# A change to a kernel

A Trainium2 kernel in Tile. Each change is traced through the code before it is run; then its result is given, and at the end why.

## The inputs

From the reference program:

~~~python
kernel_name = 'mk_seq_postln_d1_jaxref_r4_8a79c0'
~~~

The reference program's inputs, by name, type and shape:

~~~text
L0_attn_hidden_states: float32 [8, 1024, 256]
L0_attn_w_in: float32 [1024, 256]
L0_attn_w_conv: float32 [512, 1, 4]
L0_attn_w_xproj: float32 [96, 512]
L0_attn_w_dt: float32 [512, 64]
L0_attn_b_dt: float32 [512]
L0_attn_A_log: float32 [512, 16]
L0_attn_D: float32 [512]
L0_attn_w_out: float32 [256, 512]
L0_ffn_W_qkv: float32 [256, 768]
L0_ffn_b_qkv: float32 [768]
L0_ffn_W_gate: float32 [256, 8]
L0_ffn_b_gate: float32 [8]
L0_ffn_W_experts: float32 [8, 256, 256]
L0_ffn_b_experts: float32 [8, 256]
~~~

## The kernel

This version passes the check below. Parts that the changes do not touch are left out, as marked.

~~~python
from contextlib import ExitStack
import concourse.bass as bass
import concourse.tile as tile
from concourse import mybir
from concourse._compat import with_exitstack
from concourse.masks import make_identity
F32 = mybir.dt.float32
F32R = mybir.dt.float32r
AF = mybir.ActivationFunctionType
ALU = mybir.AluOpType
AX = mybir.AxisListType
PSUM = bass.MemoryType.PSUM
DRAM = bass.MemoryType.DRAM
P = 128
H = 256
DIN = 512
NS = 16
R = 64
KC = 4
CH = DIN // P
HK = H // P
LT = 512
NH = 16
HD = 16
NE = 8
EPS = 1e-5
def step(gen):
    if gen is not None:
        next(gen, None)
def drain(gen):
# ... lines 31 to 36 stand in the diff
    w_gate, b_gate, w_exp, b_exp, acc, x2T,
):
    nc = tc.nc
    NB, L, _ = x.shape
    NSTEP = L // LT
    TT = LT // P
    NM, NR, ND = 4, 4, 32
    ORDER = (0, 2, 1, 3)
# ... lines 45 to 68 stand in the diff
    nc.sync.dma_start(wx[:, :, 0 : R + NS], wxr[:, :, 0 : R + NS])
    nc.sync.dma_start(wx[:, :, R + 32 : R + 48], wxr[:, :, R + NS : R + 2 * NS])
    wd = wp.tile([R, DIN], F32, name="wd")
    nc.sync.dma_start(wd, w_dt)
    bd = wp.tile([P, CH], F32, name="bd")
    nc.sync.dma_start(bd, b_dt)
    dd = wp.tile([P, CH], F32, name="dd")
    nc.sync.dma_start(dd, d_skip)
    am = wp.tile([P, CH, 4, NR], F32, name="am")
# ... lines 78 to 98 stand in the diff
    nc.sync.dma_start(bg, b_gate.unsqueeze(0))
    one = wp.tile([1, P], F32, name="one")
    nc.gpsimd.memset(one, 1.0)
    be = wp.tile([NE, H], F32, name="be")
    nc.sync.dma_start(be, b_exp)
    we = wp.tile([P, HK, NE, H], F32, name="we")
    lower = wp.tile([P, NE, NE], F32, name="lower")
    nc.gpsimd.memset(lower, 1.0)
    nc.gpsimd.affine_select(
        out=lower, in_=lower, compare_op=ALU.is_gt, fill=0.0, base=0,
# ... lines 109 to 377 stand in the diff
        i, c, g, o = place(k)
        t = quads[k] = p5.tile([P, NR, LT], F32, tag="dz", name=f"dz_{k}")
        full = [P, NR, LT]
        if g < 2:
            nc.vector.tensor_mul(t, o["ex", c][:, :, 1, :], quads.pop(("b", k)).unsqueeze(1).to_broadcast(full))
        else:
            nc.gpsimd.tensor_mul(t, o["ex", c][:, :, 1, :], o["bt", g].unsqueeze(1).to_broadcast(full))
    def times_c(k):
        i, c, g, o = place(k)
        t = quads[k]
        nc.gpsimd.tensor_mul(t, t, o["ct", g].unsqueeze(1).to_broadcast([P, NR, LT]))
    def sum_states(k):
# ... lines 390 to 396 stand in the diff
                y[ND * r : ND * r + ND, :], sl, t[:, r, :], start=False, stop=True, skip_group_check=True
            )
    def gate(k):
        i, c, g, o = place(k)
        if g == ORDER[-1]:
# ... lines 402 to 426 stand in the diff
                load_bc(i, ORDER[3])
            for r in range(NR):
                if k < K:
                    _, c, g, _ = place(k)
                    da, t = quads.pop((k, r)), quads[k]
                    nc.vector.tensor_tensor_scan(
                        t[:, r, :], da, t[:, r, :],
                        0.0 if steps[i][1] == 0 else state[:, c, g, r : r + 1], ALU.mult, ALU.add,
                    )
                    exp(NR * k + r + 2)
                if r == 0 and 0 <= k - 2 < K:
                    sum_states(k - 2)
                if r == 1:
# ... lines 440 to 471 stand in the diff
    NB = len(acc_in)
    S = acc_in[0].shape[0]
    NT = S // P
    QB = 512
    NQ = S // QB
    TQ = QB // P
    NP = NH // 2
    HC = P // HD
    KS = 4 * HD
    RING = 3
    LEAD = 24
    TILES = 2 * NT
    PIECES = 24
    VW = HD + 1
    wp = ctx.enter_context(tc.tile_pool(name="a_w", bufs=1))
    p1 = ctx.enter_context(tc.tile_pool(name="a_1", bufs=1))
    p2 = ctx.enter_context(tc.tile_pool(name="a_2", bufs=2))
    p3 = ctx.enter_context(tc.tile_pool(name="a_3", bufs=3))
    p5 = ctx.enter_context(tc.tile_pool(name="a_5", bufs=5))
    ps_s = ctx.enter_context(tc.tile_pool(name="a_pss", bufs=3, space=PSUM))
    ps_a = ctx.enter_context(tc.tile_pool(name="a_psa", bufs=1, space=PSUM))
    ps_m = ctx.enter_context(tc.tile_pool(name="a_psm", bufs=1, space=PSUM))
    dp = ctx.enter_context(tc.tile_pool(name="a_dram", bufs=2, space=DRAM))
    wr = wp.tile([P, HK, 3 * H], F32, name="wr")
    nc.sync.dma_start(wr, w_qkv.rearrange("(k p) f -> p k f", p=P))
    bqk = wp.tile([P, 2, H // P], F32, name="bqk")
    nc.sync.dma_start(bqk, b_qk)
    bv = wp.tile([P, H], F32, name="bv")
    nc.sync.dma_start(bv, b_v.partition_broadcast(P))
    half = wp.tile([P, NT], F32, name="ahalf")
    nc.gpsimd.memset(half, -0.5)
    vaug = []
    for i in range(2):
        t = wp.tile([P, NT, NH * VW + 32 - VW], F32, name=f"vaug{i}")
        nc.gpsimd.memset(t, 1.0)
        vaug.append(t)
    qmx, kmx, qst, kst = [], [], [], []
    for i in range(RING):
        qmx.append(wp.tile([P, S], F32R, name=f"qmx{i}"))
        kmx.append(wp.tile([P, S], F32R, name=f"kmx{i}"))
        qst.append(wp.tile([KS + 2, 2, S], F32R, name=f"qst{i}"))
        t = wp.tile([KS + 2, 2, S], F32R, name=f"kst{i}")
        nc.gpsimd.memset(t[KS : KS + 2].bitcast(F32), 1.0)
        kst.append(t)
    def prep(b, o):
        acc = p2.tile([P, NT, H], F32, tag="acc", name=f"acc_{b}")
        nc.sync.dma_start(acc, acc_in[b].rearrange("(t p) h -> p t h", p=P))
        o["acc"] = acc
        xT = p2.tile([P, HK, S], F32, tag="xT", name=f"axT_{b}")
        nc.sync.dma_start(xT, x2T[b])
        yield
        yield
        o["d"] = []
        for c in range(H // P):
            d = dp.tile([2, P, 2, 2, S], F32, tag=f"qk{c}", name=f"qk_{b}_{c}")
            o["d"].append(d)
            for a in range(2):
                for q in range(NQ):
                    pq = ps_m.tile([P, QB], F32, tag="mm", name=f"pq_{b}_{c}_{a}_{q}")
                    for k in range(HK):
                        nc.tensor.matmul(
                            pq, wr[:, k, a * H + c * P : a * H + (c + 1) * P], xT[:, k, q * QB : (q + 1) * QB],
                            start=(k == 0), stop=(k == HK - 1),
                        )
                    hl = p3.tile([P, 2, QB], F32R, tag="hl", name=f"hl_{b}_{c}_{a}_{q}")
                    nc.scalar.activation(hl[:, 0, :], pq, AF.Identity, bias=bqk[:, a, c : c + 1])
                    nc.vector.scalar_tensor_tensor(
                        hl[:, 1, :], pq, bqk[:, a, c : c + 1], hl[:, 0, :].bitcast(F32), ALU.add, ALU.subtract
                    )
                    for i in range(2):
                        dst = d[a, :, :, i, :] if a == 0 else d[a, :, i, :, :]
                        nc.sync.dma_start(dst[:, :, q * QB : (q + 1) * QB], hl.bitcast(F32))
                    yield
        va = vaug[b % 2]
        o["v"] = va
        for t2 in range(NT // 2):
            pv = ps_m.tile([P, 2, H], F32, tag="mm", name=f"pv_{b}_{t2}")
            for j in range(2):
                t = 2 * t2 + j
                for k in range(HK):
                    nc.tensor.matmul(
                        pv[:, j, :], xT[:, k, t * P : (t + 1) * P], wr[:, k, 2 * H :],
                        start=(k == 0), stop=(k == HK - 1),
                    )
            for j in range(2):
                nc.vector.tensor_add(
                    va[:, 2 * t2 + j, 0 : NH * VW].rearrange("p (h d) -> p h d", d=VW)[:, :, 0:HD],
                    pv[:, j, :].rearrange("p (h d) -> p h d", d=HD), bv.rearrange("p (h d) -> p h d", d=HD),
                )
            yield
    pairs = [(b, p) for b in range(NB) for p in range(NP)]
    work = [{} for _ in range(NB)]
    def rows_of(i, a):
        b, p = pairs[i]
        c, r = divmod(2 * p, HC)
        return work[b]["d"][c][a, HD * r : HD * r + 2 * HD].rearrange("d i j s -> (d i j) s")
    def load_max(i):
        if i < len(pairs):
            for a, t in ((0, qmx[i % RING]), (1, kmx[i % RING])):
                nc.sync.dma_start(t.bitcast(F32), rows_of(i, a))
    def load_pair(i):
        if i < len(pairs):
# ... lines 574 to 576 left out
    def maxima():
        def insert(i, mn):
            pt = ps_m.tile([P, P], F32, tag="mm", name=f"pm_{i}")
            nc.tensor.transpose(pt[:TILES, :], mn, ident)
            mr = p2.tile([TILES, 2, P], F32R, tag="mr", name=f"mr_{i}")
            nc.scalar.copy(mr[:, 0, :], pt[:TILES, :])
            nc.vector.tensor_sub(mr[:, 1, :], pt[:TILES, :], mr[:, 0, :].bitcast(F32))
# ... lines 584 to 590 left out
        for i, (b, p) in enumerate(pairs):
            qt_, kt_ = qmx[i % RING], kmx[i % RING]
            mh = p2.tile([P, 2, NT, NQ], F32, tag="mh", name=f"mh_{b}_{p}")
            for t in range(NT):
                for kh in range(NQ):
                    s = ps_s.tile([P, 2, QB], F32, tag="s", name=f"sm_{b}_{p}_{t}_{kh}")
                    for hh in range(2):
                        rows = slice(KS * hh, KS * hh + KS)
# ... lines 599 to 602 left out
                    nc.vector.tensor_reduce(mh[:, :, t, kh], s, AX.X, ALU.max)
# ... lines 604 to 606 left out
            mn = p2.tile([P, TILES], F32, tag="mn", name=f"mn_{b}_{p}")
            nc.vector.tensor_reduce(mn.rearrange("p (h t) -> p h t", h=2), mh, AX.X, ALU.max, negate=True)
# ... lines 609 to 613 left out
    def score(n):
        i, m = divmod(n, TILES)
        kt, hh = divmod(m, 2)
        qt_, kt_ = qst[i % RING], kst[i % RING]
        s = ps_s.tile([P, S], F32, tag="s", name=f"sc_{i}_{kt}_{hh}")
        for q in range(NQ):
            cols = slice(q * QB, (q + 1) * QB)
            nc.tensor.matmul(s[:, cols], kt_[:, hh, kt * P : (kt + 1) * P], qt_[:, hh, cols], start=True, stop=True)
        e = live[n] = p5.tile([P, S], F32, tag="es", name=f"es_{i}_{kt}_{hh}")
        nc.scalar.activation(e, s, AF.Exp, scale=HD**-0.5)
        if m == TILES - 1:
            load_pair(i + RING)
    def weigh(n):
        i, m = divmod(n, TILES)
        kt = m // 2
        b, p = pairs[i]
        va = work[b]["v"]
        if kt == 0:
            live["av"] = ps_a.tile([P, QB], F32, tag="av", name=f"av_{i}")
        av = live["av"]
        es = [live.pop(n), live.pop(n + 1)]
# ... lines 635 to 641 left out
        if kt == NT - 1:
            avs = live["avs"] = p2.tile([P, QB], F32, tag="avs", name=f"avs_{i}")
            nc.scalar.copy(avs, av)
    def collect(i):
        b, p = pairs[i]
        avs, acc = live.pop("avs"), work[b]["acc"]
        pt = ps_m.tile([P, TQ, NQ, 2, 32], F32, tag="mm", name=f"pa_{i}")
        for t in range(TQ):
            nc.tensor.transpose(
                pt[:, t].rearrange("p q h s -> p (q h s)"), avs[:, t * P : (t + 1) * P], ident
            )
        rc = p2.tile([P, TQ, NQ, 2, 1], F32, tag="rc", name=f"rc_{i}")
        nc.vector.reciprocal(rc, pt[:, :, :, :, HD : HD + 1])
        ot = p2.tile([P, NQ, TQ, 2, HD], F32, tag="ot", name=f"ot_{i}")
        for q in range(NQ):
            nc.vector.tensor_mul(
                ot[:, q], pt[:, :, q, :, 0:HD], rc[:, :, q].to_broadcast([P, TQ, 2, HD])
            )
        dst = acc[:, :, 2 * HD * p : 2 * HD * (p + 1)]
        nc.gpsimd.tensor_add(dst, dst, ot.rearrange("p q t h d -> p (q t) (h d)"))
    def normalize(b):
        acc = work[b]["acc"]
        mv = p2.tile([P, NT, 2], F32, tag="ln_mv", name=f"mv_a{b}")
        for t in range(NT):
            st = p2.tile([P, 6], F32, tag="ln_st", name=f"st_a{b}_{t}")
            nc.vector.bn_stats(st, acc[:, t, :])
            nc.vector.bn_aggr(mv[:, t, :], st)
            if t % 2:
                yield
        ve = p2.tile([P, NT], F32, tag="ln_ve", name=f"ve_a{b}")
        nc.vector.tensor_scalar_add(ve, mv[:, :, 1], EPS)
        rs = p2.tile([P, NT], F32, tag="ln_rs", name=f"rs_a{b}")
        nc.gpsimd.tensor_tensor(rs, ve, half, ALU.pow)
        yield
        yield
        for t in range(NT):
            nc.vector.tensor_scalar(
                acc[:, t, :], acc[:, t, :], mv[:, t, 0:1], rs[:, t : t + 1], ALU.subtract, ALU.mult
            )
            if t % 2:
                yield
        nc.sync.dma_start(out[b].rearrange("(t p) h -> p t h", p=P), acc)
    drain(prep(0, work[0]))
    for i in range(RING):
        load_max(i)
        load_pair(i)
    ALL = TILES * len(pairs)
    PER = TILES * NP
    eng = mybir.EngineType
    with tc.manual_schedule(engines={eng.PE, eng.Activation, eng.DVE, eng.Pool}):
        mx = maxima()
        for _ in range(LEAD):
            step(mx)
        gens, due = [], 0.0
        for n in range(ALL + 7):
            b, m = divmod(n, PER)
            if m == 8 and b + 1 < NB:
                gens.append(prep(b + 1, work[b + 1]))
            if m == PER - LEAD - 2:
                while gens:
                    drain(gens.pop(0))
            due += PIECES / (PER - LEAD - 12)
            step(mx)
            if n % 2 == 0 and 0 <= n - 4 < ALL:
                weigh(n - 4)
            if n < ALL:
                score(n)
            done = (n - 6) // TILES - 1
            if (n - 6) % TILES == 0 and 0 <= done < len(pairs):
                collect(done)
                if done % NP == NP - 1:
                    gens.insert(0, normalize(done // NP))
            elif gens and due >= 1.0:
                due = min(due - 1.0, 1.0)
                if next(gens[0], gens) is gens:
                    gens.pop(0)
        while gens:
            drain(gens.pop(0))
@with_exitstack
def tile_kernel(
    ctx: ExitStack, tc, x, w_in, w_conv, w_x, w_dt, b_dt, a_log, d_skip, w_out, sel, rep,
    w_qkv, b_qk, b_v, w_gate, b_gate, w_exp, b_exp, out,
):
    nc = tc.nc
    cpool = ctx.enter_context(tc.tile_pool(name="const", bufs=1))
    dpool = ctx.enter_context(tc.tile_pool(name="x2", bufs=1, space=DRAM))
    ident = cpool.tile([P, P], F32, name="ident")
    make_identity(nc, ident)
    NB, L, _ = x.shape
    acc = [dpool.tile([L, H], F32, tag=f"acc_{b}", name=f"acc_d{b}") for b in range(NB)]
    x2T = [dpool.tile([P, HK, L], F32, tag=f"x2T_{b}", name=f"x2T_d{b}") for b in range(NB)]
    scan_moe_layer(
        tc, ident, x, w_in, w_conv, w_x, w_dt, b_dt, a_log, d_skip, w_out, sel, rep,
        w_gate, b_gate, w_exp, b_exp, acc, x2T,
    )
    attention_layer(tc, ident, acc, x2T, w_qkv, b_qk, b_v, out)
def kernel(**inputs):
    import numpy as np
    import concourse.bacc as bacc
    from concourse.bass_utils import run_bass_kernel_spmd
    i = {k.removeprefix("L0_attn_").removeprefix("L0_ffn_"): np.asarray(v) for k, v in inputs.items()}
    b_qkv = i["b_qkv"]
# ... lines 744 to 750 stand in the diff
        "a_log": i["A_log"].reshape(CH, 4, 32, 4, 4).transpose(3, 2, 0, 4, 1).reshape(P, CH * 16),
        "d_skip": i["D"].reshape(CH, P).T,
        "w_out": i["w_out"].T,
        "sel": np.tile(np.eye(32, dtype=np.float32), (4, 1)),
        "rep": np.repeat(np.eye(NS, dtype=np.float32).reshape(NS, 4, 4)[:, :, :2].transpose(0, 2, 1), 32, axis=2).reshape(NS, 2 * P),
        "w_qkv": i["W_qkv"],
        "b_qk": b_qkv[: 2 * H].reshape(2, H // P, P).transpose(2, 0, 1),
        "b_v": b_qkv[2 * H :],
        "w_gate": i["W_gate"],
        "b_gate": i["b_gate"],
        "w_exp": i["W_experts"],
        "b_exp": i["b_experts"],
    }
    nc = bacc.Bacc("TRN2", target_bir_lowering=False, num_devices=1)
    arrays, args = {}, []
    for name, a in laid.items():
        a = np.ascontiguousarray(a)
        arrays[f"in_{name}"] = a
        args.append(nc.dram_tensor(f"in_{name}", a.shape, mybir.dt.from_np(a.dtype), kind="ExternalInput").ap())
    out = nc.dram_tensor("out_0", laid["x"].shape, F32, kind="ExternalOutput").ap()
    with tile.TileContext(nc) as tc:
        tile_kernel(tc, *args, out)
    r = run_bass_kernel_spmd(nc, [arrays], core_ids=[0])
    return r.results[0]["out_0"]
~~~

## The check

Each version is built for the chip and then run in the instruction-level simulator with its race detector on. The run must end, and the outputs must be finite and agree with the reference within bounds. A version can fail by a data race, a semaphore race, a deadlock, NaN or inf, wrong values, a read of memory that it has not written, or a refusal by the build. The simulator fills memory that was never written with NaN and refuses most reads of bytes that still belong to an earlier tile. Tile gives a tile its slot at its first write; tiles of one tag take their slots in the order in which the code first writes them, while other ready work may be reordered; a deadlock over slots is found when the kernel is built.

## Change 1, to the kernel above

~~~diff
--- before.py
+++ after.py
@@ -31,6 +31,16 @@
     if gen is not None:
         for _ in gen:
             pass
+SLOTS = """
+- pt0 pt1 e13 e14 ph0 ph1 po0
+po1 po2 po3 ph2 ph3 pc0 pc1 e15
+- - - yt0 yt1 pc2 pc3 pg
+- px0 px1 - - pr0 pr1 -
+- - - - e0 pd0 pd1 gt
+- e1 bi0 e2 bi1 pd2 pd3 e3
+- e4 e5 e6 - pr2 pr3 e7
+- e8 e9 e10 - e11 e12 -
+""".split()
 @with_exitstack
 def scan_moe_layer(
     ctx, tc, ident, x, w_in, w_conv, w_x, w_dt, b_dt, a_log, d_skip, w_out, sel, rep,
@@ -45,24 +55,30 @@
     wp = ctx.enter_context(tc.tile_pool(name="s_w", bufs=1))
     p1 = ctx.enter_context(tc.tile_pool(name="s_1", bufs=1))
     p2 = ctx.enter_context(tc.tile_pool(name="s_2", bufs=2))
-    p4 = ctx.enter_context(tc.tile_pool(name="s_4", bufs=4))
     p5 = ctx.enter_context(tc.tile_pool(name="s_5", bufs=5))
+    p6 = ctx.enter_context(tc.tile_pool(name="s_6", bufs=6))
     ps_y = ctx.enter_context(tc.tile_pool(name="s_psy", bufs=1, space=PSUM))
     ps_a = ctx.enter_context(tc.tile_pool(name="s_psa", bufs=3, space=PSUM))
     ps_b = ctx.enter_context(tc.tile_pool(name="s_psb", bufs=1, space=PSUM))
-    ps_m = ctx.enter_context(tc.tile_pool(name="s_psm", bufs=2, space=PSUM))
-    ps_e = ctx.enter_context(tc.tile_pool(name="s_pse", bufs=1, space=PSUM))
+    ps_m = ctx.enter_context(tc.tile_pool(name="s_psm", bufs=3, space=PSUM))
     dp = ctx.enter_context(tc.tile_pool(name="s_dram", bufs=2, space=DRAM))
-    def load_x(b, s):
-        t = p4.tile([P, TT, H], F32, tag="x", name=f"x_{b}_{s}")
+    steps = [(b, s) for b in range(NB) for s in range(NSTEP)]
+    NSTEPS, QUADS = len(steps), CH * 4
+    K = NSTEPS * QUADS
+    work = [{} for _ in steps]
+    quads = {}
+    def load_x(i, tag):
+        b, s = steps[i]
+        pool = p1 if tag == "xp" else p2
+        t = work[i][tag] = pool.tile([P, TT, H], F32, tag=tag, name=f"{tag}_{b}_{s}")
         nc.sync.dma_start(t, x[b, s * LT : (s + 1) * LT, :].rearrange("(t p) h -> p t h", p=P))
-        return t
-    steps = [(b, s) for b in range(NB) for s in range(NSTEP)]
-    first_x = load_x(*steps[0])
+    load_x(0, "xp")
     wi = wp.tile([P, HK, 2 * DIN], F32, name="wi")
     nc.sync.dma_start(wi, w_in.rearrange("(k p) d -> p k d", p=P))
-    wc = wp.tile([P, CH, KC], F32, name="wc")
-    nc.sync.dma_start(wc, w_conv.rearrange("(c p) k -> p c k", p=P))
+    wc = wp.tile([P, CH, NR], F32, name="wc")
+    nc.sync.dma_start(wc, w_conv)
+    sl = wp.tile([P, ND], F32, name="sl")
+    nc.sync.dma_start(sl, sel)
     wx = wp.tile([P, CH, R + 48], F32, name="wx")
     nc.vector.memset(wx, 0.0)
     wxr = w_x.rearrange("(c p) r -> p c r", p=P)
@@ -78,21 +94,22 @@
     nc.sync.dma_start(am.rearrange("p c g r -> p (c g r)"), a_log)
     wo = wp.tile([P, CH, H], F32, name="wo")
     nc.sync.dma_start(wo, w_out.rearrange("(c p) h -> p c h", p=P))
-    sl = wp.tile([P, ND], F32, name="sl")
-    nc.sync.dma_start(sl, sel)
     rp = wp.tile([R + NS, 2, P], F32, name="rp")
     nc.sync.dma_start(rp[R : R + NS].rearrange("n g p -> n (g p)"), rep)
+    cw = wp.tile([P, CH, NR, ND], F32, name="cw")
+    for c in range(CH):
+        for r in range(NR):
+            nc.vector.tensor_scalar_mul(cw[:, c, r, :], sl, wc[:, c, r : r + 1])
     amf = am.rearrange("p c g r -> p (c g r)")
     nc.scalar.activation(amf, amf, AF.Exp)
     nc.vector.tensor_scalar_mul(amf, amf, -1.0)
     dg = wp.tile([P, CH, P], F32, name="dg")
-    dw = wp.tile([P, CH, KC, P], F32, name="dw")
     for c in range(CH):
         nc.vector.tensor_scalar_mul(dg[:, c, :], ident, dd[:, c : c + 1])
-        for k in range(KC):
-            nc.vector.tensor_scalar_mul(dw[:, c, k, :], ident, wc[:, c, k : k + 1])
     half = wp.tile([P, TT], F32, name="half")
     nc.gpsimd.memset(half, -0.5)
+    zero = wp.tile([P, KC - 1], F32, name="zero")
+    nc.gpsimd.memset(zero, 0.0)
     wg = wp.tile([P, HK, NE], F32, name="wg")
     nc.sync.dma_start(wg, w_gate.rearrange("(k p) e -> p k e", p=P))
     bg = wp.tile([1, NE], F32, name="bg")
@@ -109,269 +126,269 @@
         pattern=[[1, NE], [-1, NE]], channel_multiplier=0,
     )
     state = wp.tile([P, CH, 4, NR], F32, name="state")
-    carry = wp.tile([P, CH, KC - 1], F32, name="carry")
-    def prep(i, o, before=()):
+    def bank(name):
+        return ps_m.tile([P, LT], F32, tag="mm", name=name)
+    def transposed(name, xt, k):
+        pt = bank(name)
+        for t in range(TT):
+            nc.tensor.transpose(pt[:, t * P : (t + 1) * P], xt[:, t, k * P : (k + 1) * P], ident)
+        return pt
+    def unit_pt(i, k):
+        o = work[i]
+        pt = transposed(f"pt_{i}_{k}", o["xp"], k)
+        if k == 0:
+            o["xT"] = p1.tile([P, HK, LT], F32, tag="xT", name=f"xT_{i}")
+        yield 2, lambda: nc.scalar.copy(o["xT"][:, k, :], pt)
+    def project(name, i, col):
+        pr = bank(name)
+        for k in range(HK):
+            nc.tensor.matmul(pr, wi[:, k, col : col + P], work[i]["xT"][:, k, :], start=(k == 0), stop=(k == HK - 1))
+        return pr
+    def load_taps(i, c):
         b, s = steps[i]
-        xt = o["x"]
-        n_ = f"{b}_{s}"
-        u = o["u"] = p2.tile([P, CH, LT], F32, tag="u", name=f"u_{n_}")
-        xT = p1.tile([P, HK, LT], F32, tag="xT", name=f"xT_{n_}")
-        pts = []
+        t = work[i]["hx", c] = p2.tile([P, NR, LT], F32, tag="hx", name=f"hx_{i}_{c}")
+        src = work[i]["hd"][c].rearrange("(r d) t -> d r t", d=ND)
+        for k in range(KC):
+            nc.sync.dma_start(t[ND * k : ND * k + ND], src[:, :, s * LT + k : s * LT + k + LT])
+    def unit_ph(i, c):
+        b, s = steps[i]
+        o = work[i]
+        ph = project(f"ph_{i}_{c}", i, c * P)
+        if c == 0:
+            o["hd"] = work[i - 1]["hd"] if s else dp.tile([CH, P, KC - 1 + L], F32, tag="hd", name=f"hd_{b}")
+        def read():
+            hs = p2.tile([P, LT], F32, tag="hs", name=f"hs_{i}_{c}")
+            nc.scalar.copy(hs, ph)
+            if s == 0:
+                nc.sync.dma_start(o["hd"][c, :, 0 : KC - 1], zero)
+            nc.sync.dma_start(o["hd"][c, :, KC - 1 + s * LT : KC - 1 + (s + 1) * LT], hs)
+            if c < 2:
+                load_taps(i, c)
+        yield 2, read
+    def unit_pc(i, c):
+        o = work[i]
+        pc = o["pc", c] = bank(f"pc_{i}_{c}")
+        hx = o.pop(("hx", c))
+        for r in range(NR):
+            nc.tensor.matmul(pc[ND * r : ND * r + ND, :], cw[:, c, r, :], hx[:, r, :], start=True, stop=True)
+        if c < 2:
+            load_taps(i, c + 2)
+        def read():
+            for d in (c - 1, c):
+                o["u", d] = p6.tile([P, LT], F32, tag="u", name=f"u_{i}_{d}")
+                nc.scalar.activation(o["u", d], o.pop(("pc", d)), AF.Silu)
+        if c % 2:
+            yield 2, read
+    def unit_px(i, j):
+        o = work[i]
+        if j == 0:
+            o["px"] = bank(f"px_{i}")
+        px = o["px"]
+        for c in (2 * j, 2 * j + 1):
+            nc.tensor.matmul(px[: R + 48, :], wx[:, c, :], o["u", c], start=(c == 0), stop=(c == CH - 1))
+        def read():
+            xd = o["xd"] = p2.tile([R + 48, LT], F32, tag="xd", name=f"xd_{i}")
+            nc.scalar.copy(xd, px[: R + 48, :])
+            bc = o["bc"] = dp.tile([2, NS, LT], F32, tag="bc", name=f"bc_{i}")
+            for a in range(2):
+                nc.sync.dma_start(bc[a], xd[R + 32 * a : R + 32 * a + NS, :])
+        if j:
+            yield 2, read
+    def unit_pd(i, c):
+        o = work[i]
+        pd = o["pd", c] = bank(f"pd_{i}_{c}")
+        nc.tensor.matmul(pd, wd[:, c * P : (c + 1) * P], o["xd"][0:R, :], start=True, stop=True)
+        def read():
+            for d in (c - 1, c):
+                du = p2.tile([P, 2, LT], F32, tag="du", name=f"du_{i}_{d}")
+                nc.scalar.activation(du[:, 0, :], o.pop(("pd", d)), AF.Softplus, bias=bd[:, d : d + 1])
+                nc.gpsimd.tensor_mul(du[:, 1, :], du[:, 0, :], o["u", d])
+                dl = o["dl", d] = dp.tile([P, 2, LT], F32, tag=f"dl{d}", name=f"dl_{i}_{d}")
+                nc.sync.dma_start(dl, du)
+        if c % 2:
+            yield 2, read
+    def unit_pr(i, c):
+        o = work[i]
+        o["pr", c] = project(f"pr_{i}_{c}", i, DIN + c * P)
+        if c == 0:
+            o["g"] = p2.tile([P, CH, LT], F32, tag="g", name=f"g_{i}")
+        def read():
+            for d in (c - 1, c):
+                nc.scalar.activation(o["g"][:, d, :], o.pop(("pr", d)), AF.Silu)
+        if c % 2:
+            yield 2, read
+    def unit_po(i, t):
+        o = work[i]
+        xt = o["xf"]
+        if t == 0:
+            for key, shape in (("mv", [P, TT, 2]), ("rs", [P, TT]), ("nm", [P, TT])):
+                o[key] = p1.tile(shape, F32, tag=f"ln_{key}", name=f"{key}_s{i}")
+        mv, rs, nm = o["mv"], o["rs"], o["nm"]
+        po = bank(f"po_{i}_{t}")
+        for c in range(CH):
+            nc.tensor.matmul(
+                po[:, 0:H], o["g"][:, c, t * P : (t + 1) * P], wo[:, c, :], start=(c == 0), stop=(c == CH - 1)
+            )
+        def read():
+            nc.vector.tensor_add(xt[:, t, :], po[:, 0:H], xt[:, t, :])
+            st = p2.tile([P, 6], F32, tag="ln_st", name=f"st_s{i}_{t}")
+            nc.vector.bn_stats(st, xt[:, t, :])
+            nc.vector.bn_aggr(mv[:, t, :], st)
+        def scale():
+            nc.gpsimd.tensor_scalar_add(rs, mv[:, :, 1], EPS)
+            nc.gpsimd.tensor_tensor(rs, rs, half, ALU.pow)
+            nc.gpsimd.tensor_mul(nm, mv[:, :, 0], rs)
+            nc.gpsimd.tensor_scalar_mul(nm, nm, -1.0)
+        def apply():
+            for j in (t - 1, t):
+                nc.scalar.activation(xt[:, j, :], xt[:, j, :], AF.Identity, bias=nm[:, j : j + 1], scale=rs[:, j : j + 1])
+        yield 2, read
+        if t == TT - 1:
+            yield 3, scale
+        if t % 2:
+            yield 10 - (TT - 1 - t) // 2, apply
+    def unit_yt(i, k):
+        b, s = steps[i]
+        o = work[i]
+        pt = transposed(f"yt_{i}_{k}", o["xf"], k)
+        if k == 0:
+            o["yT"] = p1.tile([P, HK, LT], F32, tag="yT", name=f"yT_{i}")
+        def read():
+            nc.scalar.copy(o["yT"][:, k, :], pt)
+            if k == HK - 1:
+                nc.sync.dma_start(x2T[b][:, :, s * LT : (s + 1) * LT], o["yT"])
+        yield 2, read
+    def unit_pg(i, _):
+        o = work[i]
+        pg = bank(f"pg_{i}")[:, 0 : TT * NE].rearrange("p (t e) -> p t e", e=NE)
+        for t in range(TT):
+            for k in range(HK):
+                nc.tensor.matmul(
+                    pg[:, t, :], o["yT"][:, k, t * P : (t + 1) * P], wg[:, k, :], start=(k == 0), stop=False
+                )
+            nc.tensor.matmul(pg[:, t, :], one, bg, start=False, stop=True)
+        full = [P, TT, NE, NE]
+        lg = p1.tile([P, TT, NE], F32, tag="lg", name=f"lg_{i}")
+        mx = p1.tile([P, TT], F32, tag="gmx", name=f"gmx_{i}")
+        ex = p1.tile([P, TT, NE], F32, tag="gex", name=f"gex_{i}")
+        sm = p1.tile([P, TT, 1], F32, tag="gsm", name=f"gsm_{i}")
+        gt = p1.tile(full, F32, tag="ggt", name=f"ggt_{i}")
+        eq = p1.tile(full, F32, tag="geq", name=f"geq_{i}")
+        rk = p1.tile([P, TT, NE], F32, tag="grk", name=f"grk_{i}")
+        cb = o["cb"] = p1.tile([P, TT, NE], F32, tag="gcb", name=f"gcb_{i}")
+        def logits():
+            nc.scalar.copy(lg, pg)
+            nc.vector.tensor_reduce(mx, pg, AX.X, ALU.max, negate=True)
+        def compare():
+            for t in range(TT):
+                nc.scalar.activation(ex[:, t, :], pg[:, t, :], AF.Exp, bias=mx[:, t : t + 1], accum_out=sm[:, t, :])
+            other = lg.unsqueeze(2).to_broadcast(full)
+            own = pg.unsqueeze(3).to_broadcast(full)
+            nc.vector.tensor_tensor(gt, other, own, ALU.is_gt)
+            nc.vector.tensor_tensor(eq, other, own, ALU.is_equal)
+        def ties():
+            nc.vector.reciprocal(sm, sm)
+            nc.gpsimd.tensor_mul(eq, eq, lower.unsqueeze(1).to_broadcast(full))
+            nc.gpsimd.tensor_add(gt, gt, eq)
+        def rank():
+            nc.vector.tensor_reduce(rk, gt, AX.X, ALU.add)
+        def chosen():
+            nc.gpsimd.tensor_scalar(rk, rk, 1.5, None, ALU.is_lt)
+            nc.gpsimd.tensor_mul(ex, ex, sm.to_broadcast([P, TT, NE]))
+            nc.gpsimd.tensor_mul(cb, rk, ex)
+        yield 2, logits
+        yield 3, compare
+        yield 4, ties
+        yield 8, rank
+        yield 9, chosen
+    def unit_gt(i, _):
+        o = work[i]
+        pc = bank(f"pgt_{i}")
+        for t in range(TT):
+            nc.tensor.matmul(pc[:NE, t * P : (t + 1) * P], o["cb"][:, t, :], ident, start=True, stop=True)
+        def read():
+            o["cT"] = p1.tile([NE, LT], F32, tag="gcT", name=f"gcT_{i}")
+            nc.scalar.copy(o["cT"], pc[:NE, :])
+        yield 2, read
+    def unit_bi(i, t2):
+        o = work[i]
+        pe = bank(f"pbi_{i}_{t2}").rearrange("p (e f) -> p e f", e=2)
+        for j in range(2):
+            t = 2 * t2 + j
+            nc.tensor.matmul(pe[:, j, :], o["cT"][:, t * P : (t + 1) * P], be, start=True, stop=True)
+        xt = o["xf"][:, 2 * t2 : 2 * t2 + 2, :]
+        yield 2, lambda: nc.vector.tensor_add(xt, pe, xt)
+    def unit_e(i, n):
+        b, s = steps[i]
+        o = work[i]
+        t, e2 = divmod(n, NE // 2)
+        xt = o["xf"]
+        pe = bank(f"pe_{i}_{n}")
         for k in range(HK):
-            pt = ps_m.tile([P, LT], F32, tag="mm", name=f"pt_{n_}_{k}")
-            for t in range(TT):
-                nc.tensor.transpose(pt[:, t * P : (t + 1) * P], xt[:, t, k * P : (k + 1) * P], ident)
-            yield 0.5
-            pts.append(pt)
-        yield 0
-        for k in range(HK):
-            nc.scalar.copy(xT[:, k, :], pts[k])
-        for c0 in range(0, CH, 2):
-            phs, hss, pcs = [], [], []
-            for c in (c0, c0 + 1):
-                ph = ps_m.tile([P, LT], F32, tag="mm", name=f"ph_{n_}_{c}")
-                for k in range(HK):
-                    nc.tensor.matmul(
-                        ph, wi[:, k, c * P : (c + 1) * P], xT[:, k, :], start=(k == 0), stop=(k == HK - 1)
-                    )
-                phs.append(ph)
-                yield 2
-            yield 0
+            nc.tensor.matmul(
+                pe, o["yT"][:, k, t * P : (t + 1) * P],
+                we[:, k, 2 * e2 : 2 * e2 + 2, :].rearrange("p e f -> p (e f)"),
+                start=(k == 0), stop=(k == HK - 1),
+            )
+        def read():
             for j in range(2):
-                c = c0 + j
-                hs = p2.tile([P, KC - 1 + LT], F32, tag="hs", name=f"hs_{n_}_{c}")
-                nc.scalar.copy(hs[:, KC - 1 :], phs[j])
-                if s == 0:
-                    nc.gpsimd.memset(hs[:, 0 : KC - 1], 0.0)
-                else:
-                    nc.scalar.copy(hs[:, 0 : KC - 1], carry[:, c, :])
-                if s + 1 < NSTEP:
-                    nc.scalar.copy(carry[:, c, :], hs[:, LT:])
-                hss.append(hs)
-            for j in range(2):
-                pc = ps_m.tile([P, LT], F32, tag="mm", name=f"pc_{n_}_{c0 + j}")
-                for k in range(KC):
-                    nc.tensor.matmul(
-                        pc, dw[:, c0 + j, k, :], hss[j][:, k : k + LT], start=(k == 0), stop=(k == KC - 1)
-                    )
-                    if k % 2:
-                        yield 2
-                pcs.append(pc)
-            yield 0
-            yield 0
-            for j in range(2):
-                nc.scalar.activation(u[:, c0 + j, :], pcs[j], AF.Silu)
-            if c0 == 0:
-                yield from before
-        g = o["g"] = p2.tile([P, CH, LT], F32, tag="g", name=f"g_{n_}")
-        px = ps_m.tile([P, LT], F32, tag="mm", name=f"px_{n_}")
-        for c in range(CH):
-            nc.tensor.matmul(px[: R + 48, :], wx[:, c, :], u[:, c, :], start=(c == 0), stop=(c == CH - 1))
-            if c % 2:
-                yield 2
-        yield 0
-        yield 0
-        xd = o["xd"] = p2.tile([R + 48, LT], F32, tag="xd", name=f"xd_{n_}")
-        nc.scalar.copy(xd, px[: R + 48, :])
-        bc = o["bc"] = dp.tile([2, NS, LT], F32, tag="bc", name=f"bc_{n_}")
-        for a in range(2):
-            nc.sync.dma_start(bc[a], xd[R + 32 * a : R + 32 * a + NS, :])
-        o["dl"] = []
-        for c0 in range(0, CH, 2):
-            pds = []
-            for c in (c0, c0 + 1):
-                pd = ps_m.tile([P, LT], F32, tag="mm", name=f"pd_{n_}_{c}")
-                nc.tensor.matmul(pd, wd[:, c * P : (c + 1) * P], xd[0:R, :], start=True, stop=True)
-                pds.append(pd)
-            yield 2
-            yield 0
-            yield 0
-            for j in range(2):
-                c = c0 + j
-                du = p2.tile([P, 2, LT], F32, tag="du", name=f"du_{n_}_{c}")
-                nc.scalar.activation(du[:, 0, :], pds[j], AF.Softplus, bias=bd[:, c : c + 1])
-                nc.gpsimd.tensor_mul(du[:, 1, :], du[:, 0, :], u[:, c, :])
-                dl = dp.tile([P, 2, LT], F32, tag=f"dl{c}", name=f"dl_{n_}_{c}")
-                nc.sync.dma_start(dl, du)
-                o["dl"].append(dl)
-        for c0 in range(0, CH, 2):
-            prs = []
-            for c in (c0, c0 + 1):
-                pr = ps_m.tile([P, LT], F32, tag="mm", name=f"pr_{n_}_{c}")
-                for k in range(HK):
-                    nc.tensor.matmul(
-                        pr, wi[:, k, DIN + c * P : DIN + (c + 1) * P], xT[:, k, :], start=(k == 0), stop=(k == HK - 1)
-                    )
-                prs.append(pr)
-                yield 2
-            yield 0
-            yield 0
-            for j in range(2):
-                nc.scalar.activation(g[:, c0 + j, :], prs[j], AF.Silu)
+                e = 2 * e2 + j
+                nc.vector.scalar_tensor_tensor(
+                    xt[:, t, :], pe[:, j * H : (j + 1) * H], o["cb"][:, t, e : e + 1], xt[:, t, :], ALU.mult, ALU.add
+                )
+            if n == 2 * NE - 1:
+                nc.sync.dma_start(acc[b][s * LT : (s + 1) * LT, :].rearrange("(t p) h -> p t h", p=P), xt)
+        yield 2, read
+    ahead = {"pt": unit_pt, "ph": unit_ph, "pc": unit_pc, "px": unit_px, "pd": unit_pd, "pr": unit_pr}
+    behind = {"po": unit_po, "yt": unit_yt, "pg": unit_pg, "gt": unit_gt, "bi": unit_bi, "e": unit_e}
+    due = {}
+    def slot(t):
+        i, j = divmod(t, len(SLOTS))
+        if j == 8 and 0 <= i + 2 < NSTEPS:
+            load_x(i + 2, "xp")
+        if j == 2 and 0 < i <= NSTEPS:
+            load_x(i - 1, "xf")
+        for read in due.pop(t, ()):
+            read()
+        name = SLOTS[j].rstrip("0123456789")
+        n = int(SLOTS[j][len(name) :] or 0)
+        reads = ()
+        if name in ahead and i + 1 < NSTEPS:
+            reads = ahead[name](i + 1, n)
+        elif name in behind:
+            m = i - 2 if name == "e" and j < 16 else i - 1
+            if 0 <= m < NSTEPS:
+                reads = behind[name](m, n)
+        for later, read in reads:
+            due.setdefault(t + later, []).append(read)
+    def place(k):
+        i, cj = divmod(k, QUADS)
+        c, j = divmod(cj, 4)
+        return i, c, ORDER[j], work[i]
     def copy_b(k):
         i, c, g, o = place(k)
         pb = quads["b", k] = ps_b.tile([P, LT], F32, tag="pb", name=f"pb_{k}")
         nc.tensor.matmul(pb, rp[R : R + NS, g, :], o["xd"][R : R + NS, :], start=True, stop=True)
     def load_bc(i, g):
-        o, n_ = work[i], f"{i}_{g}"
+        o = work[i]
         for a, tag in ((0, "bt"), (1, "ct")):
             if a == 1 or g > 1:
-                t = o[tag, g] = p1.tile([P, LT], F32, tag=f"{tag}{g}", name=f"{tag}_{n_}")
+                t = o[tag, g] = p1.tile([P, LT], F32, tag=f"{tag}{g}", name=f"{tag}_{i}_{g}")
                 for m in range(NM):
                     row = o["bc"][a, 4 * m + g : 4 * m + g + 1]
                     nc.sync.dma_start(t[ND * m : ND * m + ND], row.to_broadcast([ND, LT]))
     def load_chunk(i, c):
-        t = p2.tile([P, NR, 2, LT], F32, tag="ex", name=f"ex_{i}_{c}")
-        src = work[i]["dl"][c].rearrange("(r d) a t -> d r (a t)", d=ND)
+        t = work[i]["ex", c] = p2.tile([P, NR, 2, LT], F32, tag="ex", name=f"ex_{i}_{c}")
+        src = work[i].pop(("dl", c)).rearrange("(r d) a t -> d r (a t)", d=ND)
         for m in range(NM):
             nc.sync.dma_start(t[ND * m : ND * m + ND].rearrange("d r a t -> d r (a t)"), src)
-        work[i]["ex", c] = t
-    def finish(i, o):
-        b, s = steps[i]
-        n_ = f"{b}_{s}"
-        yg, xt = o["g"], o["x"]
-        for t2 in range(TT // 2):
-            po = ps_m.tile([P, 2, H], F32, tag="mm", name=f"po_{n_}_{t2}")
-            for j in range(2):
-                t = 2 * t2 + j
-                for c in range(CH):
-                    nc.tensor.matmul(
-                        po[:, j, :], yg[:, c, t * P : (t + 1) * P], wo[:, c, :],
-                        start=(c == 0), stop=(c == CH - 1),
-                    )
-                yield 2
-            yield 0
-            nc.vector.tensor_add(po, po, xt[:, 2 * t2 : 2 * t2 + 2, :])
-            mv = p2.tile([P, 2, 2], F32, tag="ln_mv", name=f"mv_s{n_}_{t2}")
-            for j in range(2):
-                st = p2.tile([P, 6], F32, tag="ln_st", name=f"st_s{n_}_{t2}_{j}")
-                nc.vector.bn_stats(st, po[:, j, :])
-                nc.vector.bn_aggr(mv[:, j, :], st)
-            rs = p2.tile([P, 2], F32, tag="ln_rs", name=f"rs_s{n_}_{t2}")
-            nc.gpsimd.tensor_scalar_add(rs, mv[:, :, 1], EPS)
-            nc.gpsimd.tensor_tensor(rs, rs, half[:, 0:2], ALU.pow)
-            yield 0
-            yield 0
-            for j in range(2):
-                nc.vector.tensor_scalar(
-                    xt[:, 2 * t2 + j, :], po[:, j, :], mv[:, j, 0:1], rs[:, j : j + 1], ALU.subtract, ALU.mult
-                )
-        moes.append(experts(i, o))
-    def experts(i, o):
-        b, s = steps[i]
-        n_ = f"{b}_{s}"
-        xt = o["x"]
-        cols = slice(s * LT, (s + 1) * LT)
-        yield 0
-        yT = p1.tile([P, HK, LT], F32, tag="yT", name=f"yT_{n_}")
-        for k in range(HK):
-            pt = ps_e.tile([P, LT], F32, tag="me", name=f"yt_{n_}_{k}")
-            for t in range(TT):
-                nc.tensor.transpose(pt[:, t * P : (t + 1) * P], xt[:, t, k * P : (k + 1) * P], ident)
-            yield 0.5
-            yield 0
-            nc.scalar.copy(yT[:, k, :], pt)
-        nc.sync.dma_start(x2T[b][:, :, cols], yT)
-        pg = ps_e.tile([P, 2, TT, NE], F32, tag="me", name=f"pg_{n_}")
-        for t in range(TT):
-            for k in range(HK):
-                nc.tensor.matmul(
-                    pg[:, 0, t, :], yT[:, k, t * P : (t + 1) * P], wg[:, k, :], start=(k == 0), stop=False
-                )
-            nc.tensor.matmul(pg[:, 0, t, :], one, bg, start=False, stop=True)
-        yield 2
-        yield 0
-        lg = p1.tile([P, TT, NE], F32, tag="lg", name=f"lg_{n_}")
-        nc.scalar.copy(lg, pg[:, 0])
-        mx = p1.tile([P, TT], F32, tag="gmx", name=f"gmx_{n_}")
-        nc.vector.tensor_reduce(mx, pg[:, 0], AX.X, ALU.max, negate=True)
-        yield 0
-        ex = p1.tile([P, TT, NE], F32, tag="gex", name=f"gex_{n_}")
-        sm = p1.tile([P, TT], F32, tag="gsm", name=f"gsm_{n_}")
-        for t in range(TT):
-            nc.scalar.activation(ex[:, t, :], pg[:, 0, t, :], AF.Exp, bias=mx[:, t : t + 1], accum_out=sm[:, t : t + 1])
-        full = [P, TT, NE, NE]
-        other = lg.unsqueeze(2).to_broadcast(full)
-        own = pg[:, 0].unsqueeze(3).to_broadcast(full)
-        gt = p1.tile(full, F32, tag="ggt", name=f"ggt_{n_}")
-        nc.vector.tensor_tensor(gt, other, own, ALU.is_gt)
-        eq = p1.tile(full, F32, tag="geq", name=f"geq_{n_}")
-        nc.vector.tensor_tensor(eq, other, own, ALU.is_equal)
-        yield 0
-        nc.vector.reciprocal(sm, sm)
-        nc.gpsimd.tensor_mul(eq, eq, lower.unsqueeze(1).to_broadcast(full))
-        nc.gpsimd.tensor_add(gt, gt, eq)
-        yield 0
-        for t in range(TT):
-            nc.scalar.activation(pg[:, 1, t, :], ex[:, t, :], AF.Copy, scale=sm[:, t : t + 1])
-        yield 0
-        yield 0
-        yield 0
-        rk = p1.tile([P, TT, NE], F32, tag="grk", name=f"grk_{n_}")
-        nc.vector.tensor_reduce(rk, gt, AX.X, ALU.add)
-        cb = p1.tile([P, TT, NE], F32, tag="gcb", name=f"gcb_{n_}")
-        nc.vector.scalar_tensor_tensor(cb, rk, 1.5, pg[:, 1], ALU.is_lt, ALU.mult)
-        yield 0
-        yield 0
-        cT = p1.tile([NE, LT], F32, tag="gcT", name=f"gcT_{n_}")
-        pc = ps_e.tile([P, LT], F32, tag="me", name=f"pg2_{n_}")
-        for t in range(TT):
-            nc.tensor.matmul(pc[:NE, t * P : (t + 1) * P], cb[:, t, :], ident, start=True, stop=True)
-        yield 1
-        yield 0
-        nc.scalar.copy(cT, pc[:NE, :])
-        yield 0
-        for t2 in range(TT // 2):
-            pe = ps_e.tile([P, 2, H], F32, tag="me", name=f"pb2_{n_}_{t2}")
-            for j in range(2):
-                t = 2 * t2 + j
-                nc.tensor.matmul(pe[:, j, :], cT[:, t * P : (t + 1) * P], be, start=True, stop=True)
-            yield 1
-            yield 0
-            nc.vector.tensor_add(xt[:, 2 * t2 : 2 * t2 + 2, :], pe, xt[:, 2 * t2 : 2 * t2 + 2, :])
-        for t in range(TT):
-            for e2 in range(NE // 2):
-                pe = ps_e.tile([P, 2, H], F32, tag="me", name=f"pe_{n_}_{t}_{e2}")
-                for k in range(HK):
-                    nc.tensor.matmul(
-                        pe.rearrange("p e f -> p (e f)"), yT[:, k, t * P : (t + 1) * P],
-                        we[:, k, 2 * e2 : 2 * e2 + 2, :].rearrange("p e f -> p (e f)"),
-                        start=(k == 0), stop=(k == HK - 1),
-                    )
-                yield 2
-                for j in range(2):
-                    e = 2 * e2 + j
-                    nc.vector.scalar_tensor_tensor(
-                        xt[:, t, :], pe[:, j, :], cb[:, t, e : e + 1], xt[:, t, :], ALU.mult, ALU.add
-                    )
-        nc.sync.dma_start(acc[b][cols, :].rearrange("(t p) h -> p t h", p=P), xt)
-    def wait(n, gen):
-        for _ in range(n):
-            yield 0
-        yield from gen
-    NSTEPS, QUADS = len(steps), CH * 4
-    K = NSTEPS * QUADS
-    work = [{} for _ in steps]
-    quads, moes = {}, []
-    work[0]["x"] = first_x
-    drain(prep(0, work[0]))
-    for g in ORDER:
-        load_bc(0, g)
-    for k in range(HK):
-        nc.sync.dma_start(we[:, k], w_exp[:, k * P : (k + 1) * P, :].rearrange("e p f -> p e f"))
-    work[1]["x"] = load_x(*steps[1])
-    def place(k):
-        i, cj = divmod(k, QUADS)
-        c, j = divmod(cj, 4)
-        return i, c, ORDER[j], work[i]
     def exp(n):
         k, r = divmod(n, NR)
         if k >= K:
             return
         i, c, g, o = place(k)
-        da = ps_a.tile([P, LT], F32, tag="da", name=f"da_{n}")
+        da = quads[k, r] = ps_a.tile([P, LT], F32, tag="da", name=f"da_{n}")
         nc.scalar.activation(da, o["ex", c][:, r, 0, :], AF.Exp, scale=am[:, c, g, r : r + 1])
-        quads[k, r] = da
     def times_b(k):
         if k >= K:
             return
@@ -390,7 +407,7 @@
         i, c, g, o = place(k)
         if g == ORDER[0]:
             y = o["y"] = ps_y.tile([P, LT], F32, tag="y", name=f"y_{i}_{c}")
-            nc.tensor.matmul(y, dg[:, c, :], o["u"][:, c, :], start=True, stop=True)
+            nc.tensor.matmul(y, dg[:, c, :], o.pop(("u", c)), start=True, stop=True)
         y, t = o["y"], quads.pop(k)
         for r in range(NR):
             nc.tensor.matmul(
@@ -402,25 +419,22 @@
             nc.vector.tensor_mul(o["g"][:, c, :], o["y"], o["g"][:, c, :])
     eng = mybir.EngineType
     with tc.manual_schedule(engines={eng.PE, eng.Activation, eng.DVE, eng.Pool}):
+        for t in range(-len(SLOTS), 0):
+            slot(t)
         load_chunk(0, 0)
+        for g in ORDER:
+            load_bc(0, g)
         load_chunk(0, 1)
+        for k in range(HK):
+            nc.sync.dma_start(we[:, k], w_exp[:, k * P : (k + 1) * P, :].rearrange("e p f -> p e f"))
         copy_b(0)
         times_b(0)
         copy_b(2)
         times_b(1)
         exp(0)
         exp(1)
-        gens, credit = [], 0.0
         for k in range(K + 2):
             i, cj = divmod(k, QUADS)
-            if cj == 0 and i <= NSTEPS:
-                last = finish(i - 1, work[i - 1]) if i else ()
-                gens.append(prep(i + 1, work[i + 1], last) if i + 1 < NSTEPS else wait(12, last))
-            if cj == 8 and i + 2 < NSTEPS:
-                work[i + 2]["x"] = load_x(*steps[i + 2])
-            if cj == 14 and i + 1 < NSTEPS:
-                while gens:
-                    drain(gens.pop(0))
             if cj > 12 and i + 1 < NSTEPS:
                 load_bc(i + 1, ORDER[cj - 13])
             if cj == 0 and 0 < i < NSTEPS:
@@ -440,32 +454,18 @@
                     times_b(k + 2)
                     if cj % 4 == 3 and k // 4 + 2 < CH * NSTEPS:
                         load_chunk(*divmod(k // 4 + 2, CH))
-                if r == 3 and k % 2 == 0 and k + 4 < K:
-                    copy_b(k + 4)
                 if r == 2 and 0 <= k - 2 < K:
                     gate(k - 2)
-                credit = min(credit + 1.7, 3.0)
-                if gens:
-                    load = next(gens[0], None)
-                    if load is None:
-                        gens.pop(0)
-                    else:
-                        credit -= load
-                if moes and (credit > 0 or len(moes) > 1):
-                    load = next(moes[0], None)
-                    if load is None:
-                        moes.pop(0)
-                    else:
-                        credit -= load
-            if k < K:
-                _, c, g, _ = place(k)
-                if steps[i][1] + 1 < NSTEP:
-                    nc.scalar.copy(state[:, c, g, :], quads[k][:, :, LT - 1])
-                times_c(k)
-        while gens:
-            drain(gens.pop(0))
-        while moes:
-            drain(moes.pop(0))
+                if r == 3:
+                    if k % 2 == 0 and k + 4 < K:
+                        copy_b(k + 4)
+                    if k < K:
+                        if steps[i][1] + 1 < NSTEP:
+                            nc.scalar.copy(state[:, c, g, :], quads[k][:, :, LT - 1])
+                        times_c(k)
+                slot(NR * k + r)
+        for t in range(NR * (K + 2), len(SLOTS) * (NSTEPS + 1) + 18):
+            slot(t)
 @with_exitstack
 def attention_layer(ctx, tc, ident, acc_in, x2T, w_qkv, b_qk, b_v, out):
     nc = tc.nc
@@ -744,7 +744,7 @@
     laid = {
         "x": i["hidden_states"],
         "w_in": i["w_in"].T,
-        "w_conv": i["w_conv"].reshape(DIN, KC),
+        "w_conv": i["w_conv"].reshape(CH, 4, 32, KC).transpose(3, 2, 0, 1).reshape(P, CH, 4),
         "w_x": i["w_xproj"].T,
         "w_dt": i["w_dt"].T,
         "b_dt": i["b_dt"].reshape(CH, P).T,
~~~

### Trace

1. Hunks in order.
- `SLOTS`: a 64-entry table, new.
- Pools: `s_4` goes, `s_6` comes; `ps_m` has 3 buffers, `ps_e` is gone.
- `load_x(i, tag)` fills tag `xp` (bufs 1) or `xf` (bufs 2).
- Weights: `wc` is `[P, CH, NR]`, `cw` replaces `dw`, `sl` loads earlier, `zero` is new, `carry` is gone.
- `prep`, `finish` and `experts` become units `pt ph pc px pd pr po yt pg gt bi e` with delayed reads in `due`. Conv taps pass through DRAM tile `hd` and SBUF tag `hx`.
- `sum_states` pops `("u", c)`.
- The main loop calls `slot(NR * k + r)`, with a prologue from -64 and a tail.
- `w_conv` gets a host layout of `(P, CH, 4)`.

2. PSUM count: `ps_y` 1 + `ps_a` 3 + `ps_b` 1 + `ps_m` 3 = 8 banks, as many as the 8 the Trainium skill's PSUM page gives. The old sum was 1+3+1+2+1 = 8.

3. Can three `mm` banks hang the in-order engines? A slot runs its due reads before its unit.
- Slots 13-15: `pc0`, `pc1`, `e15` are live, three; slot 16 reads both `pc`.
- Slots 21-23: `pc2`, `pc3`, `pg`; slot 24 frees the pair, `pg` is last read by `compare` at 26, `px` opens at 25.
- Slots 37-39: `e0` is read at 38 before `pd1`; then `pd0`, `pd1`, `gt`, with the pair read at 40.
- Slots 45-47: `bi1` is read at 46; then `pd2`, `pd3`, `e3`, read from 48.
- Slots 53-55: `pr2`, `pr3`, `e7`, read from 56. Slots 62 to 6: never more than two.

A fourth live bank never arises, so each first write finds its predecessor's read earlier in code.

4. Conv path. Host index is p = 32k+d, so `wc[32k+d, c, r]` is tap k of channel 128c+32r+d. `t[ND * k : ND * k + ND]` receives `hd` rows 32r+d, columns s*512+k on. `cw[:, c, r, :]` is `sl` times that scalar, so `pc[32r+d]` sums four taps of the right channel. Columns 0-2 come from `zero` when s is 0, or from the previous step's write. For `hd[2]`: `ph2` at 11 is read at 13, before `pc0` in slot 13 calls `load_taps(i, 2)`. `hd[3]` is written in slot 14 ahead of `pc1`. Four `start=True` matmuls share a bank; the Trainium skill's PSUM page has a first matmul clear bits only in the quadrants written, and each here owns one quadrant. Values hold.

5. Tag `u`, six slots. `sum_states` drops `u` c at slot 16c+8 (k-2 = 4c, r = 0), before `slot` runs. At 16: u1-u3 of step i plus two new, five. At 24: u1 is gone, so u2, u3, two new, two more: six. It fits.

6. Other reuse.
- `xT` of i+1 is written at 3; the old one's last matmul was at 54.
- `g` of i+1 is first written at 32; i-1's copy was last read by `po3` at 10.
- Gate of the last chunk runs in the next step at cj = 1, r = 2, just before slot 6, and `po0` is at 7.
- `xf` of m spans slot 2 of m+1 to slot 17 of m+2, so two buffers suffice.
- `yT` is rewritten at 21; `e15` for the older step read it at 15.
- `cb` is written at 23+9 = 32 and the older one's last reader is `e15`'s read at 17.
- `dl0` is written at 40 and `load_chunk` of the next step's chunk 0 is at 45; `bc` is written at 28 and `load_bc` starts at 52.

All closed by code position.

7. SBUF growth: `hx` +16 KiB; `dw` to `cw` -6, `x` 16 to `xp`+`xf` 12 -4, `u` 16 to 12 -4; about +2 KiB, with the total not formable. GpSimd operands in `scale`, `ties`, `chosen` are all SBUF, so its lack of PSUM access is respected.

8. Post-LN chain in `unit_po`. `po0..po3` sit at indices 7, 8, 9, 10. Reads: 9, 10, 11, 12, filling `xt[:, t, :]` with the residual sum and `mv`. `scale` is yielded by t = 3 at delay 3, slot 13, after all four `mv`. `yield 10 - (TT - 1 - t) // 2, apply`:
- t = 1: 10 - (2 // 2) = 9, slot 8+9 = 17, rows 0 and 1.
- t = 3: 10 - 0 = 10, slot 10+10 = 20, rows 2 and 3.

9. Is every `apply` ahead of its reader? Row 2 of the table is `- - - yt0 yt1 pc2 pc3 pg`, so `yt0` is index 19 and `yt1` index 20. `unit_yt` calls `transposed(f"yt_{i}_{k}", o["xf"], k)`, whose loop covers `for t in range(TT)`, all four token tiles. At slot 19 only the slot-17 apply has been emitted. So `yt0` transposes rows 0 and 1 normalised, but rows 2 and 3 as raw sums `po + x`. At slot 20 the due apply precedes `yt1`, so k = 1 is fully normalised.

10. Could dependencies repair this? The transposes of `xt[:, 2:4]` come earlier in code than the in-place activation, so the tracked edge is write-after-read: the activation waits for the transposes. The bytes were written at slots 11-12, so neither a race nor a stale-slot read arises. The result is fixed: `yT[:, 0, 256:512]` holds unnormalised features 0-127 for half the tokens of each step.

11. Reach: `yT` goes to `x2T` (attention's Q, K, V input), to `pg` (router logits and top-2 ranks) and to every `pe` expert matmul. Raw sums lack mean subtraction and the rstd factor, so gates can pick other experts and all products shift. The values remain finite.

12. Tail: slots run to 64*(NSTEPS+1)+17, which includes the last `e15` read at 17 and the final `acc` store. Nothing is dropped.

13. Weighing: banks, tags, conv layout and DRAM ordering closed. The one fault is certain on every schedule: `yt0` at 19 ahead of the slot-20 apply. No build refusal or hang was found before it. The forecast is finite outputs outside the bounds; the remaining doubt is how far the raw sums stand from their normalised form.

Verdict before the run: it gives wrong values (chance of passing: 5 in 100).

### Result

The version was refused by the build.

~~~text
ValueError: Not enough space for pool "s_6" with 12 kb per partition, max_allocated=0 in MemoryType.SB. There was 11.21875 kb per partition left
  Pool allocated at kernel.py:59
  line 772, in kernel: tile_kernel(tc, *args, out)
~~~

## Trying a fix

The message reports that `s_6`, six 2 KiB `u` tiles, needs 12 KiB per partition and finds 11.21875 KiB: 0.78125 KiB, or 800 bytes, are missing. Recounted, `s_1` holds 28.65625 KiB, `s_2` 88.0625 and `s_5` 40, beside the weights. The two 8 KiB `hx` tiles are the new load that outweighs the cuts; they carry the new convolution, and the six `u` tiles are all needed. A repair must supply 800 bytes from tiles that never live together. `gcT` takes 2 KiB of `s_1` and lives only from slot 41 to `bi1` at 44; `hs` is filled at 7, 8, 13 and 14. Sharing the `hs` tag frees 2 KiB without removing a buffer. Separately, step 9's ordering fault is mended by moving both applies one slot earlier.

~~~diff
--- before.py
+++ after.py
@@ -247,5 +247,5 @@
             yield 3, scale
         if t % 2:
-            yield 10 - (TT - 1 - t) // 2, apply
+            yield 9 - (TT - 1 - t) // 2, apply
     def unit_yt(i, k):
         b, s = steps[i]
@@ -308,5 +308,5 @@
             nc.tensor.matmul(pc[:NE, t * P : (t + 1) * P], o["cb"][:, t, :], ident, start=True, stop=True)
         def read():
-            o["cT"] = p1.tile([NE, LT], F32, tag="gcT", name=f"gcT_{i}")
+            o["cT"] = p2.tile([NE, LT], F32, tag="hs", name=f"gcT_{i}")
             nc.scalar.copy(o["cT"], pc[:NE, :])
         yield 2, read
~~~

The space left becomes 13.21875 KiB against 12. The shared ring brings no cycle: `cT` waits for earlier `hs` stores, and the next `hs` at slot 71 follows `bi1`. The applies move to slots 16 and 19, after `scale` at 13; due reads precede `yt0` in slot 19. PSUM stays at eight banks. The remaining risk is a numerical or scheduling fault in the rewritten units that the refused build hid. Chance of passing: 85 in 100.

The patched version passed the check.

The run confirms that the scan layer now builds and passes; the patched version was not run on a chip. The patch cures the space fault. "Without removing a buffer" is false: `gcT` loses its own slot, and its copy now also waits for earlier `hs` stores. By the same count, moving `hs` to `p1` would free as much, which no run tested; so the 800 bytes need not come "from tiles that never live together". No run tested the `apply` hunk alone.

## Why change 1 failed

All SBUF pools that are open together must fit into one partition; the rule comes from the message. Before the change the convolution read `hs` directly and kept its history in `carry`, a tile of 48 bytes per partition, so no multi-buffer tap tile was needed and the scan layer fitted.

On a chip. The build refuses this version, so no program exists and nothing reaches a chip.

The trace in hindsight. Step 7 went wrong: "about +2 KiB, with the total not formable". The growth was right, but the total could be formed, since the scan layer's tiles are all printed. Padding small tiles to 32 bytes: `ident` 512, `s_w` 40352, `s_1` 29344, `s_2` 90176, `s_5` 40960, together 201344. With `u`, 213632 bytes stand against about 208 KiB, 212992, which the Trainium skill's SBUF page gives as usable. That is 640 over; the build counted 800, so 160 bytes are not accounted for by this sum. The trace did not set the growth against the space that the passing kernel left.

Steps 9 to 11 named a second fault in the order of `apply` and `yt0`. It stands in the failing code, but the build stopped first, so its effect was never run. The patched version mends it together with the space, and its pass does not show what that fault alone would have done. Step 13 therefore ranked a later fault first and wrongly found no build refusal.

To carry over. When a change adds to the SBUF that a kernel's tiles take, as `hx` does here, add up in bytes the pools that are open together against the roughly 208 KiB per partition, even if the net growth is only 2 KiB.
